# A change to a kernel

A Trainium2 kernel in raw Bass. Each change is traced through the code before it is run; then its result is given, and at the end why.

## The inputs

From the reference program:

~~~python
kernel_name = 'mk_recurrent_d2_jaxref_r8_a46f0c'
~~~

The reference program's inputs, by name, type and shape:

~~~text
L0_attn_hidden_states: float32 [8, 512, 256]
L0_attn_Wq: float32 [256, 2048]
L0_attn_Wk: float32 [256, 1024]
L0_attn_Wv: float32 [256, 1024]
L0_attn_Wg: float32 [256, 8]
L0_attn_Wc: float32 [2048, 256]
L0_attn_bc: float32 [256]
L0_ffn_Wr: float32 [32, 256]
L0_ffn_br: float32 [32]
L0_ffn_W1: float32 [32, 128, 256]
L0_ffn_W2: float32 [32, 256, 128]
L0_ffn_Ws1: float32 [256, 256]
L0_ffn_Ws2: float32 [256, 256]
L1_attn_Wu: float32 [256, 256]
L1_attn_bu: float32 [256]
L1_attn_Wv: float32 [256, 256]
L1_attn_bv: float32 [256]
L1_attn_Wg1: float32 [64, 256]
L1_attn_bg1: float32 [64]
L1_attn_Wg2: float32 [256, 64]
L1_attn_bg2: float32 [256]
L1_attn_conv_w: float32 [256, 1, 3]
L1_attn_conv_b: float32 [256]
L1_ffn_w_router: float32 [256, 16]
L1_ffn_we1: float32 [16, 256, 128]
L1_ffn_we3: float32 [16, 256, 128]
L1_ffn_we2: float32 [16, 128, 256]
L1_ffn_ws1: float32 [256, 512]
L1_ffn_ws3: float32 [256, 512]
L1_ffn_ws2: float32 [512, 256]
~~~

## The kernel

This version passes the check below. Parts that the changes do not touch are left out, as marked.

~~~python
from contextlib import ExitStack, contextmanager
import concourse.bass as bass
from concourse import mybir
F32 = mybir.dt.float32
F32R = mybir.dt.float32r
ALU = mybir.AluOpType
ACT = mybir.ActivationFunctionType
AX_X = mybir.AxisListType.X
P = 128
NB, T, D = 8, 512, 256
KC = D // P
TT = T // P
NT = NB * TT
HKV, REP, DH = 8, 2, 128
E0, TOP0, G0, TOPG0 = 32, 6, 8, 4
SHARED0 = 2
SCALE0 = 2.5
E1, TOP1 = 16, 4
SHARED1 = 4
# ... lines 20 to 34 left out
GROUP = 4
# ... lines 36 to 42 left out
        self.sem, self.per = sem, per
    def prime(self, engine, left=0):
        engine.sem_inc(self.sem, 2 * self.per - left)
    def __call__(self, i, k=None):
        return self.sem, i * self.per + (2 * self.per + (self.per if k is None else k))
class Space:
    def __init__(self, nc, ctx, tag):
        self.nc, self.ctx, self.tag, self.sems = nc, ctx, tag, []
    def sb(self, name, shape, dt=F32):
        return self.ctx.enter_context(self.nc.sbuf_tensor(f"{self.tag}_{name}", shape, dt))
    def ps(self, name, shape):
        return self.ctx.enter_context(self.nc.psum_tensor(f"{self.tag}_{name}", shape, F32))
    def sem(self, name):
        self.sems.append(self.ctx.enter_context(self.nc.semaphore(f"{self.tag}_{name}")))
        return self.sems[-1]
    @contextmanager
    def block(self):
        with self.nc.Block() as block:
            yield block
        for sem in self.sems:
            self.nc.gpsimd.sem_clear(sem)
    def steps(self, name, per):
        return Steps(self.sem(name), per)
# ... lines 66 to 69 left out
def constants(nc, c):
    with ExitStack() as ctx:
        s = Space(nc, ctx, "cst")
        filled, shaped = s.sem("filled"), s.sem("shaped")
        block = ctx.enter_context(s.block())
        @block.gpsimd
        def _(pool):
            pool.memset(c.mean[:, :], 1.0 / D)
            pool.memset(c.ones[:, :], 1.0)
            pool.memset(c.ones_r[:, :].bitcast(F32), 1.0)
            pool.memset(c.eps_ln[:, :], EPS_LN)
            pool.memset(c.eps_norm[:, :], EPS_NORM)
            pool.memset(c.ident[:, :], 0.0).then_inc(filled, 1)
            pool.memset(c.upto[:, :], 1.0).then_inc(filled, 1)
            pool.wait_ge(filled, 2)
            pool.affine_select(out=c.ident[:, :], in_=c.ident[:, :], compare_op=ALU.not_equal, fill=1.0,
                               base=0, pattern=[[-1, P]], channel_multiplier=1).then_inc(shaped, 1)
# ... lines 87 to 102 stand in the diff
        mean_ps = s.ps("mean", [P, 2, T])
        var_ps = s.ps("var", [P, 2, T])
        log_ps = s.ps("log", [P, 2, T])
        tok_ps = s.ps("tok", [P, 2, T])
        rw_cleared, rw_loaded, rw_split = s.sem("rw_cleared"), s.sem("rw_loaded"), s.sem("rw_split")
        x_loaded = [s.steps(f"x_loaded{q}", 16) for q in range(2)]
        mean_ready = s.steps("mean_ready", 1)
        centred = s.steps("centred", KC)
        squared = s.steps("squared", KC)
        var_ready = s.steps("var_ready", 1)
        ln_var = s.steps("ln_var", 1)
        rstd_raw = s.steps("rstd_raw", 1)
        newton = s.steps("newton", 4)
        normed = s.steps("normed", KC)
        hi_ready = s.steps("hi_ready", KC)
        lo_ready = s.steps("lo_ready", KC)
        log_ready = s.steps("log_ready", 1)
# ... lines 120 to 175 stand in the diff
                for k in range(KC):
# ... lines 177 to 213 stand in the diff
                dve.wait_ge(*newton(i, 1))
                dve.scalar_tensor_tensor(out=newt[:, :], in0=var_ps[:, par], scalar=EPS_LN, in1=newt[:, :],
                                         op0=ALU.add, op1=ALU.mult).then_inc(newton.sem, 1)
                dve.wait_ge(*newton(i, 2))
                dve.tensor_scalar(newt[:, :], newt[:, :], -0.5, 1.5, ALU.mult, ALU.add).then_inc(newton.sem, 1)
# ... lines 219 to 272 stand in the diff
    def __call__(self, instruction):
        self.n += 1
        instruction.then_inc(self.sem, 1)
        self.engine.wait_ge(self.sem, self.n)
        return self.n
def decay_logs(nc, c, logits, g_rows):
    with ExitStack() as ctx:
        s = Space(nc, ctx, "dec")
# ... lines 281 to 283 left out
        before = s.sb("before", [P, NB, TT, HKV])
# ... lines 285 to 289 left out
        absz_ready, u_ready, log_ready, sums_ready, g_ready, turned, stored = (
            s.sem(n) for n in ("absz_ready", "u_ready", "log_ready", "sums_ready", "g_ready", "turned", "stored"))
        steps = s.sem("dve_steps")
        block = ctx.enter_context(s.block())
        @block.vector
        def _(dve):
# ... lines 296 to 298 left out
            dve.scalar_tensor_tensor(out=absz[:, :], in0=z[:, :], scalar=-1.0, in1=z[:, :],
                                     op0=ALU.mult, op1=ALU.max).then_inc(absz_ready, 1)
# ... lines 301 to 326 left out
        def _(act):
            act.preload_act_table_set("natural_log_exp_and_others")
            act.wait_ge(absz_ready, 1)
            act.activation(u[:, :], absz[:, :], ACT.Exp, scale=-1.0).then_inc(u_ready, 1)
        @block.tensor
        def _(pe):
            pe.wait_ge(log_ready, 1)
            pe.matmul(cum_ps[:, :, :, :].rearrange("p b j h -> p (b j h)"), c.upto[:, :], logg[:, :],
                      start=True, stop=True).then_inc(sums_ready, 1)
            pe.matmul(tot_ps[:, :, :, :].rearrange("p b j h -> p (b j h)"), c.ones[:, :], logg[:, :],
                      start=True, stop=True).then_inc(sums_ready, 1)
            pe.wait_ge(g_ready, 1)
            for half in range(2):
                mm = pe.transpose(turn_ps[:, half], g[:, :, :, :].rearrange("p b h j -> p (b h j)")[:, half * P:(half + 1) * P],
                                  c.ident[:, :])
            mm.then_inc(turned, 1)
        @block.sync
        def _(sp):
            sp.wait_ge(g_ready, 2)
            sp.dma_start(g_rows.rearrange("r (j t) -> (r j) t", t=P).rearrange("(a p) t -> p a t", p=P), g_t[:, :, :])\
              .then_inc(stored, 16)
            sp.wait_ge(stored, 16)
# ... lines 349 to 363 left out
def route0(nc, c, logits, bias_row, gates):
    with ExitStack() as ctx:
        s = Space(nc, ctx, "rt0")
        GS = E0 // G0
        bias = s.sb("bias", [P, E0])
        score = s.sb("score", [P, NT, E0])
        pair = s.sb("pair", [P, NT * G0, 6])
# ... lines 371 to 377 left out
        norm = s.sb("norm", [P, NT])
        g_t = s.sb("g_t", [P, NB, P])
        turn_ps = s.ps("turn", [P, NB, P])
        loaded, logit_ready, score_ready, gates_ready, turned, g_t_ready, stored = (
            s.sem(n) for n in ("loaded", "logit_ready", "score_ready", "gates_ready", "turned", "g_t_ready", "stored"))
        steps = s.sem("dve_steps")
        block = ctx.enter_context(s.block())
        @block.scalar
        def _(act):
            act.wait_ge(logit_ready, 1)
            act.activation(score[:, :, :], weight[:, :, :], ACT.Sigmoid).then_inc(score_ready, 1)
# ... lines 389 to 417 left out
        def _(pe):
            pe.wait_ge(gates_ready, 1)
            for b in range(NB):
                mm = pe.transpose(turn_ps[:, b], weight[:, b * TT:(b + 1) * TT].rearrange("p n e -> p (n e)"), c.ident[:, :])
            mm.then_inc(turned, 1)
        @block.sync
        def _(sp):
            sp.dma_start(bias[:, :], bias_row.to_broadcast([P, E0])).then_inc(loaded, 16)
            sp.dma_start(gates[E0:E0 + SHARED0, :].rearrange("e (n t) -> (e n) t", t=P), c.ones[0:SHARED0 * NT, :])\
              .then_inc(stored, 16)
            sp.wait_ge(g_t_ready, 1)
            store_gates(sp, gates, g_t, E0, TT, stored)
            sp.wait_ge(stored, 16 * (1 + TT))
def attention(nc, c, weights, g_rows):
    TILES = len(BANKS)
    with ExitStack() as ctx:
# ... lines 434 to 455 left out
        norm_ps = s.ps("norm", [P, T])
# ... lines 457 to 461 left out
        g_loaded = s.steps("g_loaded", 16)
# ... lines 463 to 473 left out
        squared = s.steps("squared", REP * TILES)
# ... lines 475 to 477 left out
        summed = s.steps("summed", REP)
        logged = s.steps("logged", REP)
        inv_raw = s.steps("inv_raw", REP)
        fixed = s.steps("fixed", 3 * REP)
# ... lines 482 to 484 left out
        added = s.steps("added", KC)
        block = ctx.enter_context(s.block())
        def col(w, par, part, k=0):
# ... lines 488 to 493 left out
        def walk(engine, unit):
            with engine.Fori(0, HKV // 2) as pair:
                for par in range(2):
                    i0 = pair * (2 * NB) + par * NB
                    unit(i0, 0, par, pair, (i0 + 1, 1, par), (i0 - 1, NB - 1, 1 - par))
                    with engine.Fori(1, NB - 1) as b:
                        unit(i0 + b, b, par, pair, (i0 + b + 1, b + 1, par), (i0 + b - 1, b - 1, par))
                    unit(i0 + (NB - 1), NB - 1, par, pair, (i0 + NB, 0, 1 - par), (i0 + (NB - 2), NB - 2, par))
        LAST = HKV * NB - 1
# ... lines 503 to 509 left out
        def _(sp):
            w_loaded.prime(sp, left=-16 * (NB - 2))
            g_loaded.prime(sp)
            def load_w(h, b):
                sp.wait_ge(*w_ready(h, b - 1))
                sp.dma_start(w_raw[:, :], weights[h, :, bass.ds((b - 1) * W_SLICE, W_SLICE)]).then_inc(w_loaded.sem, 16)
            def load_g(i, b, h):
                sp.wait_ge(*decay_raw(i - 1))
                sp.dma_start(g_all[:, :], g_rows[bass.ds(b * HKV + h, 1), :].to_broadcast([P, T])).then_inc(g_loaded.sem, 16)
            sp.dma_start(a[:, :, :].rearrange("p q n -> p (q n)")[:, 0:W_USED], weights[0, :, 0:W_USED]).then_inc(w0_loaded, 16)
            load_g(0, 0, 0)
            def unit(i, b, par, pair, nxt, prev):
                if middle(b):
                    load_w(pair * 2 + (par + 1), b)
                load_g(nxt[0], nxt[1], next_head(pair, par, nxt))
            walk(sp, unit)
# ... lines 526 to 650 left out
            def square(i, q, tile):
                lo, hi = BANKS[tile]
                n = q * TILES + tile
                act.wait_ge(*scored(i, n + 1))
                act.wait_ge(*a_ready(i - 1, n + 1))
                act.activation(a[:, q, lo:hi], score_ps[:, n % 2, 0:hi - lo], ACT.Square,
                               scale=DH ** -0.5).then_inc(squared.sem, 1)
# ... lines 658 to 661 left out
            def invert(i, q):
                act.wait_ge(*logged(i, q + 1))
                act.activation(inv[:, :], inv[:, :], ACT.Exp, scale=-1.0).then_inc(inv_raw.sem, 1)
# ... lines 665 to 700 left out
        def _(dve):
# ... lines 702 to 743 left out
            def add(i, b, chunk):
# ... lines 745 to 749 left out
            def unit(i, b, par, pair, nxt, prev):
# ... lines 751 to 777 left out
        def _(pool):
# ... lines 779 to 789 left out
            def y_low(i):
                pool.wait_ge(*y_hi_ready(i, 1))
                pool.tensor_tensor(y_lo[:, 0], y[:, :], y_hi[:, 0].bitcast(F32), ALU.subtract).then_inc(y_ready.sem, 1)
            def mask(i):
                pool.wait_ge(*decay_raw(i))
                pool.sem_inc(mask_begun, 1)
# ... lines 796 to 799 left out
            def apply_decay(i, q):
                if q == 0:
                    pool.wait_ge(*decay_ready(i))
                for tile, (lo, hi) in enumerate(BANKS):
                    n = q * TILES + tile
                    pool.wait_ge(*squared(i, n + 1))
# ... lines 806 to 808 left out
            pool.tensor_tensor(w_lo[:, 0, 0:W_USED], a[:, :, :].rearrange("p q n -> p (q n)")[:, 0:W_USED], w_hi[:, 0, 0:W_USED].bitcast(F32),
                               ALU.subtract).then_inc(w_ready.sem, NB - 2)
            mask(0)
            apply_decay(0, 0)
            def unit(i, b, par, pair, nxt, prev):
                apply_decay(i, 1)
                mask(nxt[0])
                y_low(i)
                if middle(b):
# ... lines 818 to 824 stand in the diff
    W_G = W_SL * (NB - 2)
    ZB = 4
    AHEAD = ZB // NZ
    with ExitStack() as ctx:
        s = Space(nc, ctx, tag)
# ... lines 830 to 836 stand in the diff
        h_hi = s.sb("h_hi", [P, GROUP, T], F32R)
        h_lo = s.sb("h_lo", [P, GROUP, T], F32R)
        z_ps = s.ps("z", [P, ZB, T])
        out_ps = s.ps("out", [P, 2, KC, T])
        acc_parts = [(NB - 1, NB), (0, 1), (1, NB - 1)]
        mixer_stored = [s.sem(f"mixer_stored{n}") for n in range(len(acc_parts))]
        cleared, cleared_ps = s.sem("acc_cleared"), s.sem("cleared_ps")
        w0_loaded = [s.sem(f"w0_loaded{e}") for e in range(GROUP)]
# ... lines 845 to 848 left out
        g_loaded = [s.steps(f"g_loaded{q}", 16) for q in range(2)]
        projected = s.steps("projected", GROUP)
        silu_ready = s.steps("silu_ready", GROUP)
        act_ready = s.steps("act_ready", GROUP)
        h_ready = s.steps("h_ready", GROUP)
        h_hi_ready = s.steps("h_hi_ready", GROUP)
# ... lines 855 to 860 stand in the diff
                i0 = g * NB
                unit(i0, g, 0, 0, 0, par, size, (i0 + 1, g, 1, par, size))
                with engine.Fori(0, NB // 2 - 1) as pair:
                    for sub in (1, 0):
                        b = pair * 2 + (2 - sub)
                        unit(i0 + b, g, b, pair + (1 - sub), sub, par, size, (i0 + b + 1, g, b + 1, par, size))
                        if split and not last:
                            split(g + 1, 1 - par, pair * 2 + (1 - sub), i0 - 1)
                unit(i0 + (NB - 1), g, NB - 1, NB // 2 - 1, 1, par, size, None if last else (i0 + NB, g + 1, 0, 1 - par, GROUP))
            with engine.Fori(0, n_full // 2) as two:
                for par in range(2):
# ... lines 872 to 877 stand in the diff
            for q in g_loaded:
                q.prime(sp)
            def load_w(g, par, part, last):
                sp.wait_ge(*w_ready(g, part))
                sp.dma_start(w_raw[:, :], weights[g, :, bass.ds(part * W_SL, W_SL)]).then_inc(w_loaded.sem, 16)
            def unit(i, g, b, pr, sub, par, size, nxt):
# ... lines 884 to 896 stand in the diff
            used.prime(pe)
            def project(i, b, par, e, inc, inc_before):
                pe.wait_ge(*(h_ready(i, (e - AHEAD + 1) * inc) if e >= AHEAD
                             else h_ready(i - 1, (GROUP // inc_before + e - AHEAD + 1) * inc_before) if inc_before < GROUP // AHEAD
                             else h_ready(i - 1, (e + 1) * inc_before)))
                for n in range(NZ):
                    for k in range(KC):
                        at = e * W_E + (n * KC + k) * P
                        mm = product3(pe, z_ps[:, (e * NZ + n) % ZB], w_hi[:, par, at:at + P], w_lo[:, par, at:at + P],
                                      c.xn_hi[:, b, k], c.xn_lo[:, b, k], k == 0, k == KC - 1)
                mm.then_inc(projected.sem, inc)
            def unit(i, g, b, pr, sub, par, size, nxt):
                inc = GROUP // size
                if nxt and isinstance(nxt[2], int) and nxt[2] == 0:
                    pe.wait_ge(*w_ready(nxt[1]))
                pe.wait_ge(*added(i - 2))
                for e in range(GROUP):
                    if nxt and e < nxt[4]:
                        project(nxt[0], nxt[2], nxt[3], e, GROUP // nxt[4], inc)
                    if e < size:
                        pe.wait_ge(*h_split(i, (e + 1) * inc))
                        for chunk in range(KC):
                            at = e * W_E + NZ * KC * P + chunk * P
                            mm = product3(pe, out_ps[:, sub, chunk], w_hi[:, par, at:at + P], w_lo[:, par, at:at + P],
                                          h_hi[:, e], h_lo[:, e], e == 0, e == size - 1)
                        mm.then_inc(used.sem, inc)
            for e in range(GROUP):
                pe.wait_ge(w0_ready, e + 1)
                project(0, 0, 0, e, 1, 1)
            walk(pe, unit)
        @block.scalar
        def _(act):
# ... lines 929 to 936 stand in the diff
                act.activation(w_hi[:, par, bass.ds(part * W_SL, W_SL)], w_raw[:, :], ACT.Copy).then_inc(w_hi_ready.sem, 1)
            def silu(i, e, inc):
                act.wait_ge(*projected(i, (e + 1) * inc))
                act.wait_ge(*(h_ready(i, (e - 1) * inc) if e >= 2 else h_ready(i - 1)))
                act.activation(act_gate[:, e % 2], z_ps[:, e * NZ % ZB], ACT.Silu).then_inc(silu_ready.sem, inc)
            def unit(i, g, b, pr, sub, par, size, nxt):
                inc = GROUP // size
                for e in range(size + 1):
                    if swiglu and e < size:
                        silu(i, e, inc)
                    if e >= 1:
# ... lines 948 to 957 stand in the diff
                counter.prime(dve)
            added.prime(dve, left=KC)
            for e in range(GROUP):
                dve.wait_ge(w0_hi_ready, e + 1)
                dve.tensor_tensor(w_lo[:, 0, e * W_E:(e + 1) * W_E], w_first[:, e],
                                  w_hi[:, 0, e * W_E:(e + 1) * W_E].bitcast(F32), ALU.subtract).then_inc(w0_ready, 1)
            dve.memset(out_ps[:, 1], 0.0).then_inc(cleared_ps, 1)
            dve.wait_ge(cleared_ps, 1)
            def low(i, e, inc):
                dve.wait_ge(*h_hi_ready(i, (e + 1) * inc))
                dve.tensor_tensor(h_lo[:, e], h[:, e % 2], h_hi[:, e].bitcast(F32), ALU.subtract).then_inc(h_split.sem, inc)
            def add(i, b, sub):
                dve.wait_ge(*used(i))
                for chunk in range(KC):
                    dve.tensor_tensor(c.acc[:, b, chunk], c.acc[:, b, chunk], out_ps[:, sub, chunk], ALU.add).then_inc(added.sem, 1)
            def unit(i, g, b, pr, sub, par, size, nxt):
                inc = GROUP // size
                if not swiglu:
                    dve.wait_ge(*g_loaded[sub](g * (NB // 2) + pr))
                for e in range(size):
                    n = (e + 1) * inc
                    z = z_ps[:, (e * NZ + NZ - 1) % ZB]
                    if swiglu:
                        dve.wait_ge(*act_ready(i, n))
                    else:
                        dve.wait_ge(*projected(i, n))
                        dve.wait_ge(*(h_ready(i, n - 2 * inc) if e >= 2 else h_ready(i - 1)))
                        dve.scalar_tensor_tensor(out=act_gate[:, e % 2], in0=z, scalar=0.0, in1=gate[:, sub, e],
                                                 op0=ALU.max, op1=ALU.mult).then_inc(act_ready.sem, inc)
                        dve.wait_ge(*act_ready(i, n))
                    dve.wait_ge(*(h_split(i, n - 2 * inc) if e >= 2 else h_split(i - 1)))
                    dve.tensor_tensor(h[:, e % 2], act_gate[:, e % 2], z, ALU.mult).then_inc(h_ready.sem, inc)
                    if e >= 1:
                        low(i, e - 1, inc)
                low(i, size - 1, inc)
                dve.wait_ge(cleared, 1 if isinstance(b, int) and b == 0 else len(acc_parts))
                if isinstance(b, int):
# ... lines 995 to 1002 stand in the diff
            if swiglu:
                act_ready.prime(pool)
            def split_w(g, par, part, last):
                pool.wait_ge(*w_hi_ready(g, part + 1))
                cols = bass.ds(part * W_SL, W_SL)
# ... lines 1008 to 1025 stand in the diff
        s = Space(nc, ctx, "rt1")
        shifted = s.sb("shifted", [P, NT, E1])
        prob = s.sb("prob", [P, NT, E1 + 8])
        top8 = s.sb("top8", [P, NT, 8])
        pick = s.sb("pick", [P, NT, E1 + 8])
        weight = s.sb("weight", [P, NT, E1])
# ... lines 1032 to 1035 left out
        shifted_ready, exp_ready, shared_ready, gates_ready, turned, g_t_ready, stored = (
            s.sem(n) for n in ("shifted_ready", "exp_ready", "shared_ready", "gates_ready", "turned", "g_t_ready", "stored"))
        steps = s.sem("dve_steps")
        block = ctx.enter_context(s.block())
        @block.scalar
        def _(act):
            act.preload_act_table_set("natural_log_exp_and_others")
            act.wait_ge(shifted_ready, 1)
            act.activation(weight[:, :, :], shifted[:, :, :], ACT.Exp).then_inc(exp_ready, 1)
        @block.gpsimd
        def _(pool):
            pool.memset(shared[:, :], 1.0 / (TOP1 + 1)).then_inc(shared_ready, 1)
        @block.vector
        def _(dve):
# ... lines 1050 to 1054 left out
            dve.tensor_tensor(shifted[:, :, :], logits[:, :, :], by_tile(), ALU.subtract).then_inc(shifted_ready, 1)
# ... lines 1056 to 1068 left out
        def _(pe):
            pe.wait_ge(gates_ready, 1)
            for n in range(NT // TILES):
                mm = pe.transpose(turn_ps[:, n], weight[:, n * TILES:(n + 1) * TILES].rearrange("p n e -> p (n e)"), c.ident[:, :])
            mm.then_inc(turned, 1)
        @block.sync
        def _(sp):
            sp.wait_ge(shared_ready, 1)
            sp.dma_start(gates[E1:E1 + SHARED1, :].rearrange("e (n t) -> (e n) t", t=P), shared[0:SHARED1 * NT, :])\
              .then_inc(stored, 16)
            sp.wait_ge(g_t_ready, 1)
            store_gates(sp, gates, g_t, E1, TILES, stored)
            sp.wait_ge(stored, 16 * (1 + TILES))
def mix(nc, c, w_mix, cols):
    U, V, G1, G2 = 0, 1, 2, 3
    with ExitStack() as ctx:
# ... lines 1085 to 1093 left out
        gate = s.sb("gate", [P, KC, T])
# ... lines 1095 to 1117 left out
        summed = s.steps("summed", KC)
# ... lines 1119 to 1125 left out
        stored = s.steps("stored", KC)
        block = ctx.enter_context(s.block())
        def walk(engine, unit, end):
            unit(0, 0, None)
            with engine.Fori(0, NB // 2 - 1) as pair:
                for par in (1, 0):
                    i = pair * 2 + (2 - par)
                    unit(i, par, i - 1)
            unit(NB - 1, 1, NB - 2)
            end(NB - 1, 1)
# ... lines 1136 to 1141 left out
        def _(sp):
            sp.dma_start(w_raw[:, :], w_mix).then_inc(w_loaded, 16)
            sp.dma_start(col[:, :], cols).then_inc(col_loaded, 16)
        @block.tensor
        def _(pe):
# ... lines 1147 to 1163 left out
            def unit(i, par, prev):
# ... lines 1165 to 1168 left out
                for n, (name, out) in enumerate((("u", u_ps), ("v", v_ps))):
                    for chunk in range(KC):
                        mm = project(out[:, chunk], i, w(name, 0, chunk), KC * P)
# ... lines 1172 to 1182 left out
        def _(act):
# ... lines 1184 to 1194 left out
            def unit(i, par, prev):
# ... lines 1196 to 1215 left out
        def _(dve):
# ... lines 1217 to 1225 left out
            def unit(i, par, prev):
# ... lines 1227 to 1242 left out
                for k in range(KC):
                    dve.scalar_tensor_tensor(out=v[:, k], in0=v_ps[:, k], scalar=cc("bv", k), in1=gate[:, k],
                                             op0=ALU.add, op1=ALU.mult).then_inc(v_ready.sem, 1)
                for k in range(KC):
                    dve.wait_ge(*u_ready(i, k + 1))
                    dve.tensor_tensor_scan(total[:, k], ones[:, :], u[:, k], 0.0, ALU.mult, ALU.add).then_inc(summed.sem, 1)
# ... lines 1249 to 1252 left out
        def _(pool):
# ... lines 1254 to 1256 left out
            pool.tensor_tensor(w_lo[:, :], w_raw[:, :], w_hi[:, :].bitcast(F32), ALU.subtract).then_inc(w_ready, 1)
# ... lines 1258 to 1262 left out
            def unit(i, par, prev):
                pool.wait_ge(*hid_hi_ready(i))
                pool.tensor_tensor(hid_lo[:, :], hid[:, :], hid_hi[:, :].bitcast(F32), ALU.subtract).then_inc(hid_split.sem, 1)
                if prev is not None:
                    prod_low(prev)
                for k in range(KC):
                    pool.wait_ge(*conv_ready(i - 1))
                    pool.tensor_tensor(xn[:, k], c.xn_hi[:, i, k].bitcast(F32), c.xn_lo[:, i, k].bitcast(F32), ALU.add)\
                        .then_inc(xn_ready.sem, 1)
                for k in range(KC):
                    pool.wait_ge(*summed(i, k + 1))
                    pool.wait_ge(*v_ready(i, k + 1))
# ... lines 1275 to 1329 stand in the diff
        class c:
            mean = s.sb("mean", [P, P])
            ones = s.sb("ones", [P, P])
            ones_r = s.sb("ones_r", [P, P], F32R)
            ident = s.sb("ident", [P, P])
# ... lines 1335 to 1340 left out
            acc = s.sb("acc", [P, NB, KC, T])
        constants(nc, c)
        g_rows = nc.dram_tensor("g_rows", (NB * HKV, T), F32).ap()
        gates0 = nc.dram_tensor("gates0", (E0 + SHARED0, NB * T), F32).ap()
        with ExitStack() as c2:
            logits = Space(nc, c2, "l0").sb("logits", [P, NT, LOG0])
            layernorm(nc, c, "ln0", a["rw0"], LOG0, logits, a["x"])
            decay_logs(nc, c, logits, g_rows)
# ... lines 1349 to 1367 stand in the diff
def lay_out(v):
    import numpy as np
    f = {n: np.asarray(x) for n, x in v.items()}
    a = {"x": np.ascontiguousarray(f["L0_attn_hidden_states"].reshape(NB, T, KC, P).transpose(0, 3, 2, 1))}
    a["rw0"] = by_chunk(np.concatenate([f["L0_ffn_Wr"].T, f["L0_attn_Wg"]], 1))
# ... lines 1373 to 1390 left out
    a["w_e0"] = groups([inward(w1), w2], (E0 + SHARED0 + GROUP - 1) // GROUP)
# ... lines 1392 to 1395 left out
    a["w_e1"] = groups([inward(ins[0]), inward(ins[1]), w2], (E1 + SHARED1) // GROUP)
# ... lines 1397 to 1423 left out
~~~

## The check

Each version is built for the chip and then run in the instruction-level simulator with its race detector on. The run must end, and the outputs must be finite and agree with the reference within bounds. A version can fail by a data race, a semaphore race, a deadlock, NaN or inf, wrong values, a read of memory that it has not written, or a refusal by the build. The simulator fills memory that was never written with NaN and refuses most reads of bytes that still belong to an earlier tile.

## Change 1, to the kernel above

~~~diff
--- before.py
+++ after.py
@@ -87,16 +87,16 @@
             pool.affine_select(out=c.upto[:, :], in_=c.upto[:, :], compare_op=ALU.is_ge, fill=0.0,
                                base=0, pattern=[[1, P]], channel_multiplier=-1).then_inc(shaped, 1)
             pool.wait_ge(shaped, 2)
-def layernorm(nc, c, tag, rw_dram, n_log, logits, x_dram, combine=None):
+def layernorm(nc, c, tag, rw_dram, n_log, logits, x_dram=None):
     with ExitStack() as ctx:
         s = Space(nc, ctx, tag)
-        x = s.sb("x", [P, 2, KC, T])
+        x_buf = s.sb("x", [P, 2, KC, T]) if x_dram is not None else None
         xc = s.sb("xc", [P, 2, KC, T])
-        sq = s.sb("sq", [P, KC, T])
+        sq = s.sb("sq", [P, 2, KC, T])
         xn = s.sb("xn", [P, 2, KC, T])
         rstd = s.sb("rstd", [P, 2, T])
         newt = s.sb("newt", [P, T])
-        lgt = s.sb("lgt", [P, T])
+        lgt = s.sb("lgt", [P, 2, T])
         rw = s.sb("rw", [P, KC, P])
         rw_hi = s.sb("rw_hi", [P, KC, P], F32R)
         rw_lo = s.sb("rw_lo", [P, KC, P], F32R)
@@ -120,56 +120,59 @@
         log_out = s.steps("log_out", 1)
         tok_ready = s.steps("tok_ready", 1)
         tok_out = s.steps("tok_out", 1)
-        if combine:
-            ffn_act = s.sb("ffn_act", [P, 2, KC, T])
-            mixer = s.sb("mixer", [P, 2, KC, T])
-            bias = s.sb("bias", [P, KC])
-            bias_loaded = s.sem("bias_loaded")
-            mixer_loaded = [s.steps(f"mixer_loaded{q}", 16) for q in range(2)]
-            ffn_ready = s.steps("ffn_ready", KC)
-            gated = s.steps("gated", KC)
-            x_ready = s.steps("x_ready", KC)
-            x_stored = [s.steps(f"x_stored{q}", 16) for q in range(2)]
         block = ctx.enter_context(s.block())
-        def rows(engine):
-            with engine.Fori(0, NB // 2) as pair:
+        def x_row(i, par, k):
+            return c.acc[:, i, k] if x_dram is None else x_buf[:, par, k]
+        def walk(engine, *parts):
+            head = max(lag for lag, _ in parts)
+            head += head % 2
+            def step(row):
+                for lag, part in parts:
+                    if row(lag):
+                        part(*row(lag))
+            def fixed(i):
+                step(lambda lag: (i - lag, (i - lag) // 2, (i - lag) % 2) if 0 <= i - lag < NB else None)
+            for i in range(head):
+                fixed(i)
+            with engine.Fori(head // 2, NB // 2) as pair:
                 for par in range(2):
-                    yield pair, par, pair * 2 + par
+                    step(lambda lag: (pair * 2 + (par - lag), pair + (par - lag) // 2, (par - lag) % 2))
+            for i in range(NB, NB + head):
+                fixed(i)
         @block.sync
         def _(sp):
             [q.prime(sp) for q in x_loaded]
+            def load(i, pair, par):
+                sp.wait_ge(*centred(i - 2))
+                sp.dma_start(x_buf[:, par], x_dram[i]).then_inc(x_loaded[par].sem, 16)
+            if x_dram is not None:
+                load(0, 0, 0)
+                load(1, 0, 1)
             sp.wait_ge(rw_cleared, 1)
             sp.dma_start(rw[:, :, 0:n_log], rw_dram).then_inc(rw_loaded, 16)
-            if combine:
-                [q.prime(sp) for q in mixer_loaded]
-                [q.prime(sp) for q in x_stored]
-                sp.dma_start(bias[:, :], combine.bias).then_inc(bias_loaded, 16)
-            for pair, par, i in rows(sp):
-                sp.wait_ge(*centred(i - 2))
-                if combine:
-                    sp.wait_ge(*x_stored[par](pair - 1))
-                sp.dma_start(x[:, par], x_dram[i]).then_inc(x_loaded[par].sem, 16)
-                if combine:
-                    sp.dma_start(mixer[:, par], combine.mixer[i]).then_inc(mixer_loaded[par].sem, 16)
-            if combine:
-                for q in x_stored:
-                    sp.wait_ge(*q(NB // 2 - 1))
+            if x_dram is not None:
+                with sp.Fori(1, NB // 2) as pair:
+                    for par in range(2):
+                        load(pair * 2 + par, pair, par)
         @block.tensor
         def _(pe):
             for counter in (mean_ready, var_ready, log_ready, tok_ready):
                 counter.prime(pe)
-            pe.wait_ge(rw_split, 2)
-            for pair, par, i in rows(pe):
-                pe.wait_ge(*(x_ready(i) if combine else x_loaded[par](pair)))
+            def mean(i, pair, par):
+                if x_dram is not None:
+                    pe.wait_ge(*x_loaded[par](pair))
                 pe.wait_ge(*centred(i - 2))
                 for k in range(KC):
-                    mm = pe.matmul(mean_ps[:, par], c.mean[:, :], x[:, par, k], start=(k == 0), stop=(k == KC - 1))
+                    mm = pe.matmul(mean_ps[:, par], c.mean[:, :], x_row(i, par, k), start=(k == 0), stop=(k == KC - 1))
                 mm.then_inc(mean_ready.sem, 1)
+            def variance(i, pair, par):
                 pe.wait_ge(*squared(i))
                 pe.wait_ge(*newton(i - 2))
                 for k in range(KC):
-                    mm = pe.matmul(var_ps[:, par], c.mean[:, :], sq[:, k], start=(k == 0), stop=(k == KC - 1))
+                    mm = pe.matmul(var_ps[:, par], c.mean[:, :], sq[:, par, k], start=(k == 0), stop=(k == KC - 1))
                 mm.then_inc(var_ready.sem, 1)
+            def log_product(i, pair, par):
+                pe.wait_ge(rw_split, 2)
                 pe.wait_ge(*hi_ready(i))
                 pe.wait_ge(*lo_ready(i))
                 pe.wait_ge(*log_out(i - 2))
@@ -177,37 +180,28 @@
                     mm = product3(pe, log_ps[:, par], rw_hi[:, k], rw_lo[:, k], c.xn_hi[:, i, k], c.xn_lo[:, i, k],
                                   k == 0, k == KC - 1)
                 mm.then_inc(log_ready.sem, 1)
+            def turn_logits(i, pair, par):
                 pe.wait_ge(*log_out(i))
                 pe.wait_ge(*tok_out(i - 2))
                 for j in range(TT):
-                    mm = pe.transpose(tok_ps[:, par, j * P:(j + 1) * P], lgt[:, j * P:(j + 1) * P], c.ident[:, :])
+                    mm = pe.transpose(tok_ps[:, par, j * P:(j + 1) * P], lgt[:, par, j * P:(j + 1) * P], c.ident[:, :])
                 mm.then_inc(tok_ready.sem, 1)
+            walk(pe, (0, mean), (4, turn_logits), (1, variance), (3, log_product))
         @block.vector
         def _(dve):
             for counter in (centred, newton, normed, tok_out):
                 counter.prime(dve)
             dve.wait_ge(rw_split, 1)
             dve.tensor_tensor(rw_lo[:, :, :], rw[:, :, :], rw_hi[:, :, :].bitcast(F32), ALU.subtract).then_inc(rw_split, 1)
-            if combine:
-                gated.prime(dve)
-                x_ready.prime(dve)
-                dve.wait_ge(bias_loaded, 16)
-            for pair, par, i in rows(dve):
-                dve.wait_ge(*x_loaded[par](pair))
-                if combine:
-                    dve.wait_ge(*mixer_loaded[par](pair))
-                    for k in range(KC):
-                        dve.wait_ge(*ffn_ready(i, k + 1))
-                        dve.scalar_tensor_tensor(out=mixer[:, par, k], in0=mixer[:, par, k], scalar=bias[:, k:k + 1],
-                                                 in1=ffn_act[:, par, k], op0=ALU.add, op1=ALU.mult).then_inc(gated.sem, 1)
-                        dve.wait_ge(*gated(i, k + 1))
-                        dve.tensor_tensor(x[:, par, k], x[:, par, k], mixer[:, par, k], ALU.add).then_inc(x_ready.sem, 1)
-                    dve.wait_ge(*x_ready(i))
+            def centre(i, pair, par):
+                if x_dram is not None:
+                    dve.wait_ge(*x_loaded[par](pair))
                 dve.wait_ge(*mean_ready(i))
                 dve.wait_ge(*squared(i - 2))
                 dve.wait_ge(*normed(i - 2))
                 for k in range(KC):
-                    dve.tensor_tensor(xc[:, par, k], x[:, par, k], mean_ps[:, par], ALU.subtract).then_inc(centred.sem, 1)
+                    dve.tensor_tensor(xc[:, par, k], x_row(i, par, k), mean_ps[:, par], ALU.subtract).then_inc(centred.sem, 1)
+            def norm(i, pair, par):
                 dve.wait_ge(*rstd_raw(i))
                 dve.wait_ge(*newton(i - 1))
                 dve.tensor_tensor(newt[:, :], rstd[:, par], rstd[:, par], ALU.mult).then_inc(newton.sem, 1)
@@ -219,54 +213,53 @@
                 dve.wait_ge(*newton(i, 3))
                 dve.tensor_tensor(rstd[:, par], rstd[:, par], newt[:, :], ALU.mult).then_inc(newton.sem, 1)
                 dve.wait_ge(*newton(i))
+                dve.wait_ge(*hi_ready(i - 2))
                 dve.wait_ge(*lo_ready(i - 2))
                 for k in range(KC):
                     dve.tensor_tensor(xn[:, par, k], xc[:, par, k], rstd[:, par], ALU.mult).then_inc(normed.sem, 1)
+            def take_logits(i, pair, par):
                 dve.wait_ge(*tok_ready(i))
                 dve.tensor_copy(logits[:, bass.ds(i * TT, TT), :],
                                 tok_ps[:, par].rearrange("p (j n) -> p j n", j=TT)[:, :, 0:n_log])\
                    .then_inc(tok_out.sem, 1)
+            walk(dve, (0, centre), (2, norm), (4, take_logits))
         @block.scalar
         def _(act):
             for counter in (squared, ln_var, rstd_raw, hi_ready, log_out):
                 counter.prime(act)
-            if combine:
-                ffn_ready.prime(act)
-            if not combine:
-                act.preload_act_table_set("natural_log_exp_and_others")
+            act.preload_act_table_set("natural_log_exp_and_others")
             act.wait_ge(rw_loaded, 16)
             act.activation(rw_hi[:, :, :], rw[:, :, :], ACT.Copy).then_inc(rw_split, 1)
-            for pair, par, i in rows(act):
-                if combine:
-                    act.wait_ge(*gated(i - 2))
-                    for k in range(KC):
-                        act.activation(ffn_act[:, par, k], c.acc[:, i, k], ACT.Silu).then_inc(ffn_ready.sem, 1)
-                    act.wait_ge(*x_ready(i))
-                    act.dma_start(combine.x_out[i], x[:, par]).then_inc(x_stored[par].sem, 16)
-                act.wait_ge(*var_ready(i - 1))
+            def square(i, pair, par):
+                act.wait_ge(*var_ready(i - 2))
                 for k in range(KC):
                     act.wait_ge(*centred(i, k + 1))
-                    act.activation(sq[:, k], xc[:, par, k], ACT.Square).then_inc(squared.sem, 1)
+                    act.activation(sq[:, par, k], xc[:, par, k], ACT.Square).then_inc(squared.sem, 1)
+            def invert(i, pair, par):
                 act.wait_ge(*var_ready(i))
                 act.wait_ge(*normed(i - 2))
                 act.activation(rstd[:, par], var_ps[:, par], ACT.Ln, bias=c.eps_ln[:, :]).then_inc(ln_var.sem, 1)
                 act.wait_ge(*ln_var(i))
                 act.activation(rstd[:, par], rstd[:, par], ACT.Exp, scale=-0.5).then_inc(rstd_raw.sem, 1)
+            def high(i, pair, par):
                 for k in range(KC):
                     act.wait_ge(*normed(i, k + 1))
                     act.activation(c.xn_hi[:, i, k], xn[:, par, k], ACT.Copy).then_inc(hi_ready.sem, 1)
+            def copy_logits(i, pair, par):
                 act.wait_ge(*log_ready(i))
-                act.wait_ge(*tok_ready(i - 1))
-                act.activation(lgt[:, :], log_ps[:, par], ACT.Copy).then_inc(log_out.sem, 1)
+                act.wait_ge(*tok_ready(i - 2))
+                act.activation(lgt[:, par], log_ps[:, par], ACT.Copy).then_inc(log_out.sem, 1)
+            walk(act, (4, copy_logits), (3, high), (0, square), (1, invert))
         @block.gpsimd
         def _(pool):
             lo_ready.prime(pool)
             pool.memset(rw[:, :, :], 0.0).then_inc(rw_cleared, 1)
-            for pair, par, i in rows(pool):
+            def low(i, pair, par):
                 for k in range(KC):
                     pool.wait_ge(*hi_ready(i, k + 1))
                     pool.tensor_tensor(c.xn_lo[:, i, k], xn[:, par, k], c.xn_hi[:, i, k].bitcast(F32), ALU.subtract)\
                         .then_inc(lo_ready.sem, 1)
+            walk(pool, (3, low))
 class Chain:
     def __init__(self, engine, sem):
         self.engine, self.sem, self.n = engine, sem, 0
@@ -818,7 +811,7 @@
                     split_w(pair * 2 + (par + 1), 1 - par, b)
                 apply_decay(nxt[0], 0)
             walk(pool, unit)
-def experts(nc, c, tag, weights, gates, n_full, last_size, swiglu, mixer_out):
+def experts(nc, c, tag, weights, gates, n_full, last_size, swiglu, mixer, x_in, x_out, bias_in=None):
     NZ = 2 if swiglu else 1
     W_E = W_E1 if swiglu else W_E0
     W_SL = w_slice(W_E)
@@ -830,7 +823,11 @@
         w_hi = s.sb("w_hi", [P, 2, W_G], F32R)
         w_lo = s.sb("w_lo", [P, 2, W_G], F32R)
         w_raw = s.sb("w_raw", [P, W_SL])
-        w_first = s.sb("w_first", [P, GROUP, W_E])
+        shared_buf = s.sb("shared_buf", [P, 2, 2, KC * T])
+        w_first = shared_buf[:, :, :, :].rearrange("p q r n -> p (q r n)")[:, 0:GROUP * W_E].rearrange("p (e n) -> p e n", e=GROUP)
+        m_buf = [shared_buf[:, 0, q].rearrange("p (k t) -> p k t", k=KC) for q in range(2)]
+        x_buf = [shared_buf[:, 1, q].rearrange("p (k t) -> p k t", k=KC) for q in range(2)]
+        bias = s.sb("bias", [P, KC])
         gate = s.sb("gate", [P, 2, GROUP, T])
         act_gate = s.sb("act_gate", [P, 2, T])
         h = s.sb("h", [P, 2, T])
@@ -855,6 +852,14 @@
         h_split = s.steps("h_split", GROUP)
         used = s.steps("used", GROUP)
         added = s.steps("added", KC)
+        bias_loaded, row_begun = s.sem("bias_loaded"), s.sem("row_begun")
+        m_loaded = [s.steps(f"m_loaded{q}", 16) for q in range(2)]
+        x_loaded = [s.steps(f"x_loaded{q}", 16) for q in range(2)]
+        acc_silu = s.steps("acc_silu", 1)
+        biased = s.steps("biased", KC)
+        gated = s.steps("gated", 1)
+        x_ready = s.steps("x_ready", 1)
+        x_stored = [s.steps(f"x_stored{q}", 16) for q in range(2)]
         block = ctx.enter_context(s.block())
         def walk(engine, unit, split=None):
             def group(g, par, size, last):
@@ -872,6 +877,21 @@
                     group(two * 2 + par, par, GROUP, False)
             group(n_full, 0, last_size, True)
         LAST = n_full * NB + NB - 1
+        def in_last(g, b):
+            return isinstance(g, int) and g == n_full and not (isinstance(b, int) and b == 0)
+        def before(b, pr, sub):
+            return b - 1, pr if sub else pr - 1, 1 - sub
+        def finish_row(engine, r, pair, par):
+            engine.wait_ge(*acc_silu(r))
+            engine.wait_ge(*m_loaded[par](pair))
+            if bias_in is not None:
+                engine.wait_ge(*biased(r))
+            engine.sem_inc(row_begun, 1)
+            engine.tensor_tensor(m_buf[par], m_buf[par], c.acc[:, r], ALU.mult).then_inc(gated.sem, 1)
+            engine.wait_ge(*gated(r))
+            engine.wait_ge(*x_loaded[par](pair))
+            engine.sem_inc(row_begun, 1)
+            engine.tensor_tensor(c.acc[:, r], x_buf[par], m_buf[par], ALU.add).then_inc(x_ready.sem, 1)
         @block.sync
         def _(sp):
             w_loaded.prime(sp, left=-16 * (NB - 2))
@@ -884,13 +904,21 @@
                 sp.wait_ge(*act_ready(i - 2))
                 src = gates[bass.ds(g * GROUP, size), bass.ds(b * T, T)]
                 sp.dma_start(gate[:, sub, 0:size], src.unsqueeze(0).to_broadcast([P, size, T])).then_inc(g_loaded[sub].sem, 16)
+                if isinstance(g, int) and g == n_full:
+                    sp.wait_ge(*x_ready(b - 2))
+                    sp.dma_start(m_buf[sub], mixer[b]).then_inc(m_loaded[sub].sem, 16)
+                    sp.dma_start(x_buf[sub], x_in[b]).then_inc(x_loaded[sub].sem, 16)
             for e in range(GROUP):
                 sp.dma_start(w_first[:, e], weights[0, :, e * W_E:(e + 1) * W_E]).then_inc(w0_loaded[e], 16)
+            if bias_in is not None:
+                sp.dma_start(bias[:, :], bias_in).then_inc(bias_loaded, 16)
+            for q in m_loaded + x_loaded:
+                q.prime(sp)
             for (b0, b1), stored in zip(acc_parts, mixer_stored):
-                sp.dma_start(mixer_out[b0:b1].rearrange("b p k t -> p b k t"), c.acc[:, b0:b1]).then_inc(stored, 16)
-            walk(sp, unit, load_w)
+                sp.dma_start(mixer[b0:b1].rearrange("b p k t -> p b k t"), c.acc[:, b0:b1]).then_inc(stored, 16)
             for stored in mixer_stored:
                 sp.wait_ge(stored, 16)
+            walk(sp, unit, load_w)
         @block.tensor
         def _(pe):
             projected.prime(pe)
@@ -929,8 +957,9 @@
             w_hi_ready.prime(act, left=2 - NB)
             silu_ready.prime(act)
             h_hi_ready.prime(act)
-            if swiglu:
-                act.preload_act_table_set("silu_and_others")
+            acc_silu.prime(act)
+            biased.prime(act)
+            act.preload_act_table_set("silu_and_others")
             def split_w(g, par, part, last):
                 act.wait_ge(*w_loaded(g, 16 * (part + 1)))
                 act.wait_ge(*used(last))
@@ -948,10 +977,23 @@
                         act.wait_ge(*h_ready(i, e * inc))
                         act.wait_ge(*used(i - 1, e * inc))
                         act.activation(h_hi[:, e - 1], h[:, (e - 1) % 2], ACT.Copy).then_inc(h_hi_ready.sem, inc)
+                if in_last(g, b):
+                    silu_row(i - 1, *before(b, pr, sub))
+            def silu_row(i, r, pair, par):
+                if bias_in is not None:
+                    act.wait_ge(*m_loaded[par](pair))
+                    for k in range(KC):
+                        act.activation(m_buf[par][:, k], m_buf[par][:, k], ACT.Identity, bias=bias[:, k:k + 1])\
+                           .then_inc(biased.sem, 1)
+                act.wait_ge(*added(i))
+                act.activation(c.acc[:, r], c.acc[:, r], ACT.Silu).then_inc(acc_silu.sem, 1)
+            if bias_in is not None:
+                act.wait_ge(bias_loaded, 16)
             for e in range(GROUP):
                 act.wait_ge(w0_loaded[e], 16)
                 act.activation(w_hi[:, 0, e * W_E:(e + 1) * W_E], w_first[:, e], ACT.Copy).then_inc(w0_hi_ready, 1)
             walk(act, unit, split_w)
+            silu_row(LAST, NB - 1, NB // 2 - 1, 1)
         @block.vector
         def _(dve):
             for counter in (h_ready, h_split) + (() if swiglu else (act_ready,)):
@@ -995,8 +1037,15 @@
                     add(i - 1, (b - 1) % NB, 1 - sub)
                 else:
                     add(i - 1, b - 1, 1 - sub)
+                if swiglu and in_last(g, b):
+                    finish_row(dve, *before(b, pr, sub))
+            if swiglu:
+                gated.prime(dve)
+                x_ready.prime(dve)
             walk(dve, unit)
             add(LAST, NB - 1, 1)
+            if swiglu:
+                finish_row(dve, NB - 1, NB // 2 - 1, 1)
         @block.gpsimd
         def _(pool):
             w_ready.prime(pool, left=2 - NB)
@@ -1008,18 +1057,33 @@
                 pool.tensor_tensor(w_lo[:, par, cols], w_raw[:, :], w_hi[:, par, cols].bitcast(F32), ALU.subtract)\
                     .then_inc(w_ready.sem, 1)
             def unit(i, g, b, pr, sub, par, size, nxt):
+                inc = GROUP // size
+                if swiglu:
+                    pool.wait_ge(*g_loaded[sub](g * (NB // 2) + pr))
+                    for e in range(size):
+                        pool.wait_ge(*silu_ready(i, (e + 1) * inc))
+                        pool.tensor_tensor(act_gate[:, e % 2], act_gate[:, e % 2], gate[:, sub, e], ALU.mult)\
+                            .then_inc(act_ready.sem, inc)
+                if in_last(g, b):
+                    store_row(*before(b, pr, sub))
+            def store_row(r, pair, par):
                 if not swiglu:
-                    return
-                inc = GROUP // size
-                pool.wait_ge(*g_loaded[sub](g * (NB // 2) + pr))
-                for e in range(size):
-                    pool.wait_ge(*silu_ready(i, (e + 1) * inc))
-                    pool.tensor_tensor(act_gate[:, e % 2], act_gate[:, e % 2], gate[:, sub, e], ALU.mult)\
-                        .then_inc(act_ready.sem, inc)
+                    finish_row(pool, r, pair, par)
+                pool.wait_ge(*x_ready(r))
+                pool.wait_ge(*x_stored[par](pair - 1))
+                pool.dma_start(x_out[r], c.acc[:, r]).then_inc(x_stored[par].sem, 16)
             for (b0, b1), stored in zip(acc_parts, mixer_stored):
                 pool.wait_ge(stored, 16)
                 pool.memset(c.acc[:, b0:b1], 0.0).then_inc(cleared, 1)
+            for q in x_stored:
+                q.prime(pool)
+            if not swiglu:
+                gated.prime(pool)
+                x_ready.prime(pool)
             walk(pool, unit, split_w)
+            store_row(NB - 1, NB // 2 - 1, 1)
+            for q in x_stored:
+                pool.wait_ge(*q(NB // 2 - 1))
 def route1(nc, c, logits, gates):
     TILES = P // E1
     with ExitStack() as ctx:
@@ -1275,55 +1339,6 @@
                     pool.wait_ge(*prod_split(i - 1))
                     pool.tensor_tensor(prod[:, k], total[:, k], v[:, k], ALU.mult).then_inc(prod_ready.sem, 1)
             walk(pool, unit, lambda i, par: prod_low(i))
-def finish(nc, c, x1, mixer, out):
-    with ExitStack() as ctx:
-        s = Space(nc, ctx, "fin")
-        x = s.sb("x", [P, 2, KC, T])
-        m = s.sb("m", [P, 2, KC, T])
-        act_ffn = s.sb("act_ffn", [P, 2, KC, T])
-        x_loaded = [s.steps(f"x_loaded{q}", 16) for q in range(2)]
-        m_loaded = [s.steps(f"m_loaded{q}", 16) for q in range(2)]
-        stored = [s.steps(f"stored{q}", 16) for q in range(2)]
-        silu_ready = s.steps("silu_ready", 1)
-        gated = s.steps("gated", 1)
-        summed = s.steps("summed", 1)
-        block = ctx.enter_context(s.block())
-        def rows(engine):
-            with engine.Fori(0, NB // 2) as pair:
-                for par in range(2):
-                    yield pair, par, pair * 2 + par
-        @block.sync
-        def _(sp):
-            for q in x_loaded + m_loaded:
-                q.prime(sp)
-            for pair, par, i in rows(sp):
-                sp.wait_ge(*stored[par](pair - 1))
-                sp.dma_start(x[:, par], x1[i]).then_inc(x_loaded[par].sem, 16)
-                sp.dma_start(m[:, par], mixer[i]).then_inc(m_loaded[par].sem, 16)
-        @block.scalar
-        def _(act):
-            silu_ready.prime(act)
-            for q in stored:
-                q.prime(act)
-            act.preload_act_table_set("silu_and_others")
-            for pair, par, i in rows(act):
-                act.wait_ge(*gated(i - 2))
-                act.activation(act_ffn[:, par], c.acc[:, i], ACT.Silu).then_inc(silu_ready.sem, 1)
-                act.wait_ge(*summed(i))
-                act.dma_start(out[i], x[:, par]).then_inc(stored[par].sem, 16)
-            for q in stored:
-                act.wait_ge(*q(NB // 2 - 1))
-        @block.vector
-        def _(dve):
-            gated.prime(dve)
-            summed.prime(dve)
-            for pair, par, i in rows(dve):
-                dve.wait_ge(*silu_ready(i))
-                dve.wait_ge(*m_loaded[par](pair))
-                dve.tensor_tensor(act_ffn[:, par], act_ffn[:, par], m[:, par], ALU.mult).then_inc(gated.sem, 1)
-                dve.wait_ge(*gated(i))
-                dve.wait_ge(*x_loaded[par](pair))
-                dve.tensor_tensor(x[:, par], x[:, par], act_ffn[:, par], ALU.add).then_inc(summed.sem, 1)
 def program(nc, a, out):
     with ExitStack() as ctx:
         s = Space(nc, ctx, "all")
@@ -1349,19 +1364,16 @@
             route0(nc, c, logits, a["br0"], gates0)
         attention(nc, c, a["w_att"], g_rows)
         mixer0 = nc.dram_tensor("mixer0", (NB, P, KC, T), F32).ap()
-        experts(nc, c, "moe0", a["w_e0"], gates0, E0 // GROUP, SHARED0, False, mixer0)
         x1 = nc.dram_tensor("x1", (NB, P, KC, T), F32).ap()
+        experts(nc, c, "moe0", a["w_e0"], gates0, E0 // GROUP, SHARED0, False, mixer0, a["x"], x1, a["bc0"])
         mixer1 = nc.dram_tensor("mixer1", (NB, P, KC, T), F32).ap()
         gates1 = nc.dram_tensor("gates1", (E1 + SHARED1, NB * T), F32).ap()
-        class combine:
-            mixer, bias, x_out = mixer0, a["bc0"], x1
         with ExitStack() as c2:
             logits = Space(nc, c2, "l1").sb("logits", [P, NT, E1])
-            layernorm(nc, c, "ln1", a["rw1"], E1, logits, a["x"], combine)
+            layernorm(nc, c, "ln1", a["rw1"], E1, logits)
             route1(nc, c, logits, gates1)
         mix(nc, c, a["w_mix"], a["cols"])
-        experts(nc, c, "moe1", a["w_e1"], gates1, (E1 + SHARED1 - 1) // GROUP, GROUP, True, mixer1)
-        finish(nc, c, x1, mixer1, out)
+        experts(nc, c, "moe1", a["w_e1"], gates1, (E1 + SHARED1 - 1) // GROUP, GROUP, True, mixer1, x1, out)
 def by_chunk(w):
     import numpy as np
     return np.ascontiguousarray(w.reshape(KC, P, -1).transpose(1, 0, 2))
~~~

### Trace

1. Hunks in diff order.
 - `layernorm` signature: `combine` goes and `x_dram` becomes optional. `x_buf` exists only with `x_dram`; `sq` and `lgt` gain a parity dimension.
 - The combine buffers go. `rows` is replaced by `x_row` and `walk(engine, *parts)`, which skews parts by a lag.
 - Tensor, vector, scalar and gpsimd bodies of `layernorm` become functions with lags. A wait on `hi_ready(i - 2)` is added in `norm`.
 - `experts` gains `mixer, x_in, x_out, bias_in`. `w_first` becomes a view of `shared_buf`, shared with `m_buf` and `x_buf`. New semaphores are `bias_loaded`, `row_begun`, `m_loaded`, `x_loaded`, `acc_silu`, `biased`, `gated`, `x_ready`, `x_stored`.
 - `finish_row`, `silu_row` and `store_row` are added on the last group, and the mixer-store waits move before the sync walk.
 - `finish` is deleted and `program` is rewired.

2. Counting rule. `prime` adds `2 * self.per - left`, and a call with row i and no k waits for `i * per + 3 * per`. With per = KC = D // P = 2, a primed counter starts at 4. Row 0 complete means 6, row 1 complete means 8. A wait on row -2 asks 2 and on row -1 asks 4, both met by the prime.

3. `walk` indices. For vector, `head = max(lag)` over 0, 2, 4 gives 4, and `head % 2` adds 0. For gpsimd, with lag 3, head is 3 + 1 = 4. The fixed steps are 0 to 3, the loop runs pair 2 and 3 (steps 4 to 7), and the tail is steps 8 to 11. At step 4, lag 3: row 4 - 3 = 1, pair 2 + (-3)//2 = 0, parity (-3) % 2 = 1. Row 1 is pair 0, parity 1, which agrees. In the tail with lag 4, step 11 gives row 7. Every row is visited once by every part, and the tuple test `if row(lag)` only drops the None cases. The indices are sound.

4. Loads, first call. `load(0, 0, 0)` waits `centred(-2)` = 2, met once vector primes `centred` to 4. `load(1, 0, 1)` asks 4, also met. Each goes to its own parity semaphore. Load 2 asks `centred(0)` = 6, which follows the reads of row 0: `centre` waits `mean_ready(i)`, so both readers of `x_buf` are finished. No overwrite.

5. PE order per step s: mean(s), turn_logits(s-4), variance(s-1), log_product(s-3). Step 0 runs mean(0) after `x_loaded[0](0)`. Step 1: mean(1), then variance(0) waits `squared(0)`, which needs `centred(0)`. Step 2: mean(2) waits `centred(0)` = 6, which vector gives at step 0. PSUM has four tensors of two banks each, as before.

6. Vector order per step s, from `walk(dve, (0, centre), (2, norm), (4, take_logits))`: `step` iterates `for lag, part in parts`, so centre(s) is issued first, then norm(s-2), then take_logits(s-4).
 - Step 0: centre(0) waits `mean_ready(0)`, `squared(-2)` = 2 and `normed(-2)` = 2. All can be met. `centred` goes 4 to 6. norm and take_logits are dropped, since 0 - 2 is negative.
 - Step 1: centre(1) waits `normed(-1)` = 4, met by the prime. `centred` goes to 8. norm(-1) is dropped.
 - Step 2: centre(2) waits `mean_ready(2)`, `squared(0)` and `dve.wait_ge(*normed(i - 2))`, which is `normed(0)` = 0*2 + 6 = 6.

7. Question: who has raised `normed` to 6 by then? The only increments are the prime (4) and `dve.tensor_tensor(xn[:, par, k], ...).then_inc(normed.sem, 1)` inside `norm`. norm(0) has lag 2, so it first appears at step 2, after centre(2) in the same vector stream. The count stands at 4 and the wait asks 6.

8. Could another reading save it? Another engine does not touch `normed`: scalar and gpsimd only wait on it or not at all. `counter.prime(dve)` has no negative `left` for it. `walk` does not sort the parts by lag; only `head` uses the maximum. Steps 0 to 3 are Python-unrolled, and step 2 calls `fixed(2)`, whose lambda gives lag 0 row 2 and lag 2 row 0, in the order written. A wait stands in vector's own instruction stream, so the later norm(0) is never reached. The wait is also a genuine buffer guard: `xc` has two parities, and centre(2) would overwrite `xc[:, 0]` before norm(0) reads it.

9. Propagation. Vector stops at centre(2). Scalar at step 2 waits `centred(2, 1)` = 4 + 4 + 1 = 9 for square(2), while the count is 8. The later high(0) at step 3 comes after that and needs `normed(0)` anyway. PE can run mean(2), variance(1), then mean(3) after `centred(1)` = 8; log_product(0) then waits `hi_ready(0)`. Gpsimd waits `hi_ready(0, 1)`. Nobody can proceed. This is in `ln0`, the first `layernorm` call, independent of timing.

10. Could something earlier fail? Before the stop, the race surface is small. `sq[:, par]` rows 0 and 1 use separate halves, and `var_ready(i - 2)` guards reuse. `invert(0)` waits `var_ready(0)` before Ln on `var_ps[:, 0]`, with ACT the only reader until `rstd_raw`. `rw` is cleared before its DMA through `rw_cleared`. Nothing unordered shows in steps 0 to 2.

11. Build-time space. In `experts` for moe1, `shared_buf` is 4 * 1024 * 4 = 16384 bytes against 4 * 768 * 4 = 12288 for the old `w_first`, taking W_E1 as 3 * KC * P = 768. With slice 512: `w_hi` and `w_lo` 24576 each, `w_raw` 2048, `gate` 16384, `act_gate` 4096, `h` 4096, `h_hi` and `h_lo` 8192 each, `bias` 8. That is 108552. The visible or implied [P, P] constants are 5 * 512 = 2560, plus `acc`, `xn_hi` and `xn_lo` at 32768 each, 100864. The sum is 209416 bytes, against the roughly 208 KiB = 212992 usable that the Trainium skill's SBUF page gives. It fits by about 3.5 KiB, unless the left-out constants are larger; those lines and `w_slice` are not printed.

12. Experts' tail, briefly. The first mixer load follows the whole earlier stream: sync's load in the last group comes after `act_ready(i - 2)` and the w-slice waits, long after `w_first` was read by scalar and vector. `finish_row` waits `acc_silu(r)`, which waits `added(i)`, so `c.acc[:, r]` is complete. `x1` is fully stored before the block ends by `pool.wait_ge(*q(NB // 2 - 1))`. No fault is found that would come first.

13. Weighing. The vector self-wait in step 7 is certain on every schedule and is met at row 2 of the first layer norm. The space total is the only thing that could act earlier, and by the printed figures it fits. The forecast is a deadlock: vector waits for `normed` = 6 with norm(0) queued behind that wait.

Verdict before the run: it deadlocks (chance of passing: 3 in 100).

### Result

The version deadlocked.

~~~text
DeadlockException: Deadlock detected!
simulate(): machine quiescent with 11 timeline(s) still parked — deadlock:
  Core 0: DVE waits for an instruction of its own.
  The program has branches, so an instruction said to be still to come may never run.
  Core 0: DVE is stuck at I-374 (TensorTensor, kernel.py:203): ln0_normed (Sem114) is 4 and must be >= 6. DVE I-388 (TensorTensor, kernel.py:219) would add 1, but comes 8 instructions after this wait, on the same engine; 11 more instructions would add to it.
  Core 0: PL is stuck at I-759 (TensorTensor, kernel.py:260): ln0_hi_ready (Sem115) is 4 and must be >= 5. ACT I-609 (Activation, kernel.py:247) would add 1, but comes 5 instructions after I-600, where ACT is stuck; 11 more instructions would add to it.
  Core 0: PE is stuck at I-156 (EventSemaphore, just before kernel.py:172): ln0_squared (Sem109) is 8 and must be >= 10. ACT I-600 (Activation, kernel.py:237) would add 1, but ACT is stuck at it; 7 more instructions would add to it.
  Core 0: ACT is stuck at 
~~~

## Trying a fix

Step 7 found this: DVE's I-374 holds ln0_normed at 4, needing 6, while norm(0)'s I-388 stands behind it. PL, PE and ACT lines follow; ACT's is cut. The vector walk must issue norm(s-2) before centre(s), keeping the xc guard; the other printed walks need no reorder.

~~~diff
--- before.py
+++ after.py
@@ -223,5 +223,5 @@
                                 tok_ps[:, par].rearrange("p (j n) -> p j n", j=TT)[:, :, 0:n_log])\
                    .then_inc(tok_out.sem, 1)
-            walk(dve, (0, centre), (2, norm), (4, take_logits))
+            walk(dve, (2, norm), (0, centre), (4, take_logits))
         @block.scalar
         def _(act):
~~~

At step s, norm(s-2) needs invert(s-2), variance(s-2), high(s-4) and low(s-4), all in step s-1 of their engines and fed by earlier vector parts. Then normed(s-2) is reached before centre(s), and take_logits(s-4) needs only step s work of PE and ACT. Counts and space stay unchanged. The remaining risk is a fault in the rewritten experts tail, which the stop in ln0 hid; its printed waits trace cleanly, but left-out lines leave doubt. Chance of passing: 84 in 100.

The patched version stopped with an error in the simulator.

~~~text
RuntimeError: Attempt to update semaphore #203 moe0_x_stored0 in software dma but it must start at 0 and instead its value is 32
~~~

### A second try, on top of the first

The first fault is gone: the run passed ln0 and reached moe0, where another fault of the change shows. The message names moe0_x_stored0, at 32 where a software DMA needs 0. A DMA issued from the GpSimd queue is software-generated, and the Trainium skill's DMA page wants its semaphore at 0 at first use. `q.prime(pool)` over `x_stored` adds 2 * 16 = 32 before `store_row` issues `pool.dma_start(x_out[r], ...)` on it. Both parities and both expert calls have this slip; the other primed load counters printed belong to sync. This repair leaves both counters unprimed yet keeps each wait for the previous store of that parity: row pair p asks 16 * p, and the end asks 16 * NB // 2 = 64. Keeping the store on gpsimd preserves its order and the other queues.

~~~diff
--- before.py
+++ after.py
@@ -860,5 +860,5 @@
         gated = s.steps("gated", 1)
         x_ready = s.steps("x_ready", 1)
-        x_stored = [s.steps(f"x_stored{q}", 16) for q in range(2)]
+        x_stored = [s.sem(f"x_stored{q}") for q in range(2)]
         block = ctx.enter_context(s.block())
         def walk(engine, unit, split=None):
@@ -1071,11 +1071,9 @@
                     finish_row(pool, r, pair, par)
                 pool.wait_ge(*x_ready(r))
-                pool.wait_ge(*x_stored[par](pair - 1))
-                pool.dma_start(x_out[r], c.acc[:, r]).then_inc(x_stored[par].sem, 16)
+                pool.wait_ge(x_stored[par], pair * 16)
+                pool.dma_start(x_out[r], c.acc[:, r]).then_inc(x_stored[par], 16)
             for (b0, b1), stored in zip(acc_parts, mixer_stored):
                 pool.wait_ge(stored, 16)
                 pool.memset(c.acc[:, b0:b1], 0.0).then_inc(cleared, 1)
-            for q in x_stored:
-                q.prime(pool)
             if not swiglu:
                 gated.prime(pool)
@@ -1084,5 +1082,5 @@
             store_row(NB - 1, NB // 2 - 1, 1)
             for q in x_stored:
-                pool.wait_ge(*q(NB // 2 - 1))
+                pool.wait_ge(q, NB // 2 * 16)
 def route1(nc, c, logits, gates):
     TILES = P // E1
~~~

Each semaphore starts at 0 and rises by 16 per store. Rows 0 and 1 ask 0; rows 6 and 7 ask 48, after three stores of their parity; the last waits ask 64 after four. The order of stores against x_ready is unchanged, and no space is added. New is a run-time wait for 0 at pair 0, which any count meets. A further fault in the row finishing of moe0 or moe1 could still be hidden. Chance of passing: 82 in 100.

The patched version passed the check.

The run confirms that unprimed `x_stored` semaphores with totals of 16 per store satisfy the check, in both experts calls, and that no later fault shows there; the patched version was not run on a chip. The patch cures the fault: the stores stay on gpsimd and each still waits for the previous store of its parity. Nothing is given up. The run does not show that this wait before each store is needed.

## Why change 1 failed

Two rules decide the case. First, a wait must not need an increment queued behind it on the same engine; this comes from the code and the message. Before the change, the vector body ran the whole of row i, its normalization included, before the subtraction of row i + 1, so `normed(i - 2)` was always raised earlier in the stream. The wait stays in the repair, because it guards the two-row `xc`. A chip would hang too; the Trainium skill's page on debugging hangs lists unsatisfiable semaphore waits as a cause.

Second, a semaphore that a software DMA increments must be 0 when that DMA first uses it, as the second message states. Before the change, the primed store counters in `layernorm` and `finish` were raised by `act.dma_start`, which is hardware-generated. Moving the stores to `pool.dma_start` while keeping the prime broke the rule. Without the prime, row pair `p` waits for a plain total of 16 * p, which is the same number of finished stores.

The trace in hindsight. Step 7 decided the first fault; step 8 rightly ruled out any other incrementer and any sorting.

Step 9 is false on where PE stops: "log_product(0) then waits `hi_ready(0)`". At step 3 PE's order is mean(3), variance(2), log_product(0). variance(2) waits `squared(2)` = 2*2 + 6 = 10 while the count is 8, so log_product(0) is not reached. The rest of step 9 holds.

Step 11's space doubt rested on left-out constants and `w_slice`. The failing version itself was built and ran in the simulator until it deadlocked, so its allocations fit.

Step 12 rightly found no fault that would come before the deadlock, but it passed over the prime of `x_stored` on a semaphore that gpsimd DMAs raise. The stop in `ln0` hid that fault until the first try; the patched version ran the expert tail to its end.

To carry over. When a loop is rewritten as lagged parts issued in a listed order, take the first step in which a part's wait asks more than the prime gives, and check that any part on the same engine whose increment it needs is issued before that wait. When a DMA moves to the gpsimd queue, check also that its semaphore is at 0 when that DMA first uses it; a prime breaks this.
